# A change to a kernel

A Trainium2 kernel in raw Bass. Each change is traced through the code before it is run; then its result is given, and at the end why.

## The kernel

This version passes the check below. Parts that the changes do not touch are left out, as marked.

~~~python
from contextlib import ExitStack
import numpy as np
import concourse.bass as bass
from concourse import mybir
F32 = mybir.dt.float32
BF16 = mybir.dt.bfloat16
F32R = mybir.dt.float32r
ALU = mybir.AluOpType
ACT = mybir.ActivationFunctionType
AX = mybir.AxisListType
P = 128
B = 64
C = 128
BANK = 512
# ... lines 15 to 23 left out
NGRP = B // G
WIN = K0 + 1
WROWS = 16
JW = P // WROWS
# ... lines 28 to 30 left out
GX = G * CH0
def ge(eng, sem, value):
    if not isinstance(value, int) or value > 0:
        eng.wait_ge(sem, value)
def mark(eng, sem):
    eng.sem_inc(sem, 1)
# ... lines 37 to 59 left out
class Weights:
    def __init__(self, area, sem):
        self.place = {}
        for entries, at in ((MLP_KEPT, 0), (MLP_RAW, size(MLP_KEPT)), (LATER, size(MLP_KEPT))):
            for name, parts, shape in entries:
                n = int(np.prod(shape))
                v = area[0:parts, at:at + n]
                self.place[name] = v.rearrange("p (a b) -> p a b", b=shape[1]) if len(shape) == 2 else v
                at += n
# ... lines 69 to 83 left out
def conv_phase(nc, sem, d, wts, feat, spare):
    with ExitStack() as ph:
        def tmp(name, shape, dt=F32):
            return ph.enter_context(nc.sbuf_tensor("cv_" + name, shape, dt))
# ... lines 88 to 94 left out
        NX = GX // P
        sdx = tmp("sdx", [P, NX * JW])
        rcx = tmp("rcx", [P, NX * JW])
        rows = tmp("rows", [P, NX * JW, WROWS])
# ... lines 99 to 119 left out
        cols = tmp("cols", [P, 9])
# ... lines 121 to 125 left out
        NT = BANK // P
# ... lines 127 to 134 left out
        pv = ph.enter_context(nc.psum_tensor("pv", [P, NT], F32))
        pr = ph.enter_context(nc.psum_tensor("pr", [P, BANK], F32))
# ... lines 137 to 155 left out
        s_poolmark, s_pemark, s_spmark = sem("s_poolmark"), sem("s_pemark"), sem("s_spmark")
# ... lines 157 to 181 left out
        def prev(i, t):
            at = [x[0] for x in slots(i)].index(t)
            if at > 0:
                return (i,) + slots(i)[at - 1]
# ... lines 186 to 195 left out
        def first_after(i, t, at):
            return t == min(x[0] for x in slots(i) if x[0] >= at)
# ... lines 198 to 222 left out
        def _(sp):
            sp.dma_start(xw[0][:, :], d["x"][:, 0, :]).then_inc(s_x, 16)
            for t, n in ((w0, "w0"), (wmask, "wmask"), (ident, "ident"), (cols, "cols"), (n0bw, "n0bw"),
# ... lines 226 to 233 left out
            with sp.Fori(0, NGRP // 2 - 1) as pair:
                for u in range(2):
                    sp.wait_ge(s_split, pair * 2 + (u + 1))
                    mark(sp, s_spmark)
# ... lines 238 to 240 left out
        def _(pool):
            def edges0(m, buf):
                pool.wait_ge(s_a0free, (m + 1) * NQ)
                mark(pool, s_poolmark)
# ... lines 245 to 247 left out
                for to, at in ((0, 4), (1, 3)):
                    pool.tensor_copy(h[:, :, to, 0:1], h[:, :, at, 0:1]).then_inc(s_halo0, 1)
                for to, at in ((e, e - 2), (e + 1, e - 3)):
                    pool.tensor_copy(h[:, :, to, M - 1:M], h[:, :, at, M - 1:M]).then_inc(s_halo0, 1)
            def edges(i, t, kind, part):
                pool.wait_ge(s_lo, n12_of(i, t))
                mark(pool, s_poolmark)
# ... lines 255 to 262 left out
            def spread(g):
# ... lines 264 to 266 left out
                mark(pool, s_poolmark)
                pool.tensor_copy(rows[:, :, 0:WROWS - 1], rcx[:, :].unsqueeze(2).broadcast_to((P, NX * JW, WROWS - 1))).then_inc(s_rows, 1)
            def split(g, u):
# ... lines 270 to 272 left out
                mark(pool, s_poolmark)
                pool.tensor_copy(xs[u][:, HI, :], xw[u][:, :]).then_inc(s_xhi, 1)
                pool.wait_ge(s_xhi, g + 1)
                mark(pool, s_poolmark)
# ... lines 277 to 288 left out
            pool.memset(rows[:, :, WROWS - 1:WROWS], 1.0)
# ... lines 290 to 297 left out
        def _(pe):
# ... lines 299 to 302 left out
            pe.matmul(pa[:, 2, 0:3], onesm[:, :], cols[:, 0:3], start=True, stop=True).then_inc(s_pprep, 1)
            def stat_z(g, u, sets):
                pe.wait_ge(s_x, (g + 1) * 16)
                if sets is not None:
# ... lines 307 to 310 left out
            def stat_v(g, sets):
                pe.wait_ge(s_zused, g + 1)
                if sets is not None:
# ... lines 314 to 317 left out
            def stat_t(g, sets):
                pe.wait_ge(s_rows, g + 1)
                if sets is not None:
                    pe.wait_ge(s_a0free, sets)
                mark(pe, s_pemark)
                for x in range(NX):
                    m = pe.transpose(pa[:, x // NT, (x % NT) * P:(x % NT + 1) * P],
                                     rows[:, x * JW:(x + 1) * JW, :].rearrange("p j r -> p (j r)"), ident[:, :])
                m.then_inc(s_tr, 1)
            def conv0(m, gp, s):
                x = xs[gp][:, :, s * CH0:(s + 1) * CH0]
# ... lines 329 to 338 left out
            def var(n, b):
# ... lines 340 to 342 left out
                for x in range(NT):
                    m = pe.matmul(pv[:, x:x + 1], sq[b][:, x * P:(x + 1) * P], vcol[:, :], start=True, stop=True)
# ... lines 345 to 350 left out
            def tile(i, u, t, kind, part, var_at=None, spread_at=None):
# ... lines 352 to 364 left out
                for at in range(total):
                    if at == var_at and prev(i, t):
                        var(n - 1, 1 - b)
                    if at == spread_at and prev(i, t):
                        spread(n - 1)
                    (a, c), k = PASSES[at // taps[kind]], at % taps[kind]
                    m = pe.matmul(pc[:, b, :], ws[:, a, first_tap[kind] + k, :], src[k][:, c], start=(at == 0), stop=(at == total - 1))
# ... lines 372 to 419 left out
        def _(act):
# ... lines 421 to 434 left out
            def deviation(n):
# ... lines 436 to 438 left out
                act.activation(sd[:, :], pv[:, :], ACT.Sqrt, bias=epsc[:, 0:1]).then_inc(s_sd, 1)
            def relu(i, t, kind, part, n, b):
# ... lines 441 to 443 left out
                act.activation(part_of(kind, part, HI), shaped(kind, yn[b][:, :]), ACT.Relu,
                               bias=cols[:, COL[kind][1]:COL[kind][1] + 1]).then_inc(s_relu, 1)
# ... lines 446 to 473 left out
        def _(dve):
# ... lines 475 to 492 left out
            dve.tensor_tensor(bc[:, :], cols[:, 0:3], pa[:, 2, 0:3], ALU.subtract)
# ... lines 494 to 524 left out
            def normalise(i, t, kind, part, n, b):
# ... lines 526 to 530 left out
                dve.scalar_tensor_tensor(yn[b][:, :], y[b][:, :], cols[:, g:g + 1], pr[:, :], ALU.mult,
                                         ALU.mult).then_inc(s_yn, 1)
            def finish(i, t, kind, part, n, b):
                dve.wait_ge(s_yn, n)
                bias = cols[:, COL[kind][1]:COL[kind][1] + 1]
# ... lines 536 to 598 left out
def mlp_phase(nc, sem, d, wts, feat, imp):
# ... lines 600 to 603 left out
    NT = B * T // BANK
    BT = BANK // T
    with ExitStack() as ph:
        def tmp(name, shape, dt=F32):
            return ph.enter_context(nc.sbuf_tensor("ml_" + name, shape, dt))
        w1, w2, w3, b12, b3 = (wts["mlp_" + n] for n in ("w1", "w2", "w3", "b12", "b3"))
# ... lines 610 to 619 left out
        p3 = ph.enter_context(nc.psum_tensor("ml_p3", [P, B], F32))
# ... lines 621 to 664 left out
        def _(act):
# ... lines 666 to 681 left out
            act.activation(imp[:, :], p3[:, :], ACT.Sigmoid, bias=b3[:, 0:1]).then_inc(s_sig, 1)
# ... lines 683 to 718 left out
def pool_phase(nc, sem, wts, feat, imp, tok):
    NB = BANK // TN
    NT = B // NB
    with ExitStack() as ph:
        def tmp(name, shape, dt=F32):
            return ph.enter_context(nc.sbuf_tensor("po_" + name, shape, dt))
        ident, upto, before, centre, iota, gb = (wts[n] for n in ("ident", "upto", "before", "centre", "iota", "n4"))
        one = tmp("one", [P, P])
        epsc = tmp("epsc", [P, 1])
        rsum = tmp("rsum", [P, B])
        cs = tmp("cs", [P, 2, B])
        share = [tmp(f"share{i}", [P, NB, TN]) for i in range(2)]
        wm = [tmp(f"wm{i}", [P, NB, TN]) for i in range(2)]
        XB = BANK // P
# ... lines 733 to 740 left out
        py = ph.enter_context(nc.psum_tensor("po_py", [P, 2, BANK], F32))
        pv = ph.enter_context(nc.psum_tensor("po_pv", [P, XB], F32))
        pr = ph.enter_context(nc.psum_tensor("po_pr", [P, BANK], F32))
# ... lines 744 to 769 left out
        def _(pe):
            wts.wait(pe)
            pe.wait_ge(s_imp, 1)
            pe.matmul(pr[:, 0:B], one[:, :], imp[:, :], start=True, stop=True).then_inc(s_sum, 1)
            pe.wait_ge(s_imp, 3)
            pe.matmul(pp[:, 0:B], upto[:, :], imp[:, :], start=True, stop=True)
            pe.matmul(pp[:, B:2 * B], before[:, :], imp[:, :], start=True, stop=True).then_inc(s_sum, 1)
            def body(it, r, has):
# ... lines 778 to 782 left out
                if has(3):
                    ge(pe, s_sq, j - 2)
                    ge(pe, s_dev, j - 3)
                    for x in range(XB):
                        m = pe.matmul(pv[:, x:x + 1], sq[1 - r][:, x * P:(x + 1) * P], vcol[:, :], start=True, stop=True)
# ... lines 788 to 808 left out
        def _(act):
            wts.wait(act)
            def body(it, r, has):
# ... lines 812 to 817 left out
                if has(3):
                    act.wait_ge(s_var, j - 2)
                    ge(act, s_diag, j - 3)
                    act.activation(sd[:, :], pv[:, :], ACT.Sqrt, bias=epsc[:, 0:1]).then_inc(s_dev, 1)
                if has(4):
# ... lines 823 to 825 left out
                    act.activation(dst, yn[r][:, :].rearrange("p (b n) -> p b n", n=TN), ACT.Relu, bias=gb[:, 1:2],
                                   scale=gb[:, 0:1]).then_inc(s_relu, 1)
# ... lines 828 to 834 left out
        def _(dve):
# ... lines 836 to 840 left out
            dve.reciprocal(rsum[:, :], pr[:, 0:B]).then_inc(s_imp, 1)
# ... lines 842 to 845 left out
            dve.tensor_copy(cs[:, :, :], pp[:, 0:2 * B].rearrange("p (a b) -> p a b", a=2)).then_inc(s_rec, 1)
# ... lines 847 to 874 left out
def layernorm(dve, act, s_v, s_a, count, x, out, work, stat, groups, width, eps):
# ... lines 876 to 890 left out
    def scalar():
# ... lines 892 to 894 left out
        act.activation(stat[:, 1, 0:groups], stat[:, 1, 0:groups], ACT.Sqrt, bias=eps, scale=1.0 / width).then_inc(s_a, 1)
    return vector, scalar
D = TN
H1, R1 = 8, 32
NH, NE, DH = 4, 4, 16
def norm_phase(nc, sem, name, tok, xn):
    with ExitStack() as ph:
        work = ph.enter_context(nc.sbuf_tensor(name + "_work", [P, B, D], F32))
        stat = ph.enter_context(nc.sbuf_tensor(name + "_stat", [P, 2, B], F32))
# ... lines 904 to 906 left out
        v, a = layernorm(nc.vector, nc.scalar, s_v, s_a, 0, tok[:, :, :], xn[:, :, 0:D], work[:, :, :], stat, B, D, epsc[:, 0:1])
# ... lines 908 to 916 left out
def attn_phase(nc, sem, wts, xn, tok):
    GB = BANK // P
    NG = B // GB
    HB = P // R1
    HG = H1 // HB
    QP = 1 + 2 * HG
    SCALE = 1.0 / float(np.sqrt(D))
    with ExitStack() as ph:
        def tmp(name, shape, dt=F32):
            return ph.enter_context(nc.sbuf_tensor("at_" + name, shape, dt))
        def bank(name, shape):
            return ph.enter_context(nc.psum_tensor("at_" + name, shape, F32))
# ... lines 929 to 932 left out
        kT = [tmp(f"kT{i}", [P, HG, HB, BANK]) for i in range(2)]
        mx = tmp("mx", [P, 2, H1])
        ex = [tmp(f"ex{i}", [P, HG, HB, P]) for i in range(2)]
        exT = [tmp(f"exT{i}", [P, HG, HB, P]) for i in range(2)]
# ... lines 937 to 939 left out
        pS = bank("pS", [P, HG, BANK])
        pT = bank("pT", [P, HG, BANK])
        pO = bank("pO", [P, HG, BANK])
        pM = bank("pM", [P, BANK])
        pR = bank("pR", [P, D])
        s_zero, s_xs, s_q, s_qev = (sem("at_" + n) for n in ("zero", "xs", "q", "qev"))
        s_pemark, s_poolmark = sem("at_pemark"), sem("at_poolmark")
        s_s, s_max, s_sub, s_exp, s_t, s_ev = (sem("at_" + n) for n in ("s", "max", "sub", "exp", "t", "ev"))
        s_pv, s_rs, s_ctx, s_ct, s_cev, s_pr, s_add = (sem("at_" + n) for n in ("pv", "rs", "ctx", "ct", "cev", "pr", "add"))
        PIECES = {(0, 1): 0, (1, 0): 1, (1, 1): 2, (2, 1): 3, (3, 0): 4}
        block = ph.enter_context(nc.Block())
        def before(it, r, slot):
            g = it * 2 + r // GB
            if isinstance(g, int) and g >= NG - 1:
                return QP * NG
            return (g + 1) * QP + sum(1 for at in PIECES if at < (r % GB, slot))
        def piece_at(it, r, slot):
            g = it * 2 + r // GB
            if isinstance(g, int) and g >= NG - 1:
                return None
            return PIECES.get((r % GB, slot))
        @block.gpsimd
        def _(pool):
            pool.tensor_copy(xs[:, :, :], xn[:, 0:GB, 0:D]).then_inc(s_xs, 1)
            with pool.Fori(1, NG) as g:
                pool.wait_ge(s_q, g * QP - (QP - 1))
                mark(pool, s_poolmark)
                pool.tensor_copy(xs[:, :, :], xn[:, bass.ds(g * GB, GB), 0:D]).then_inc(s_xs, 1)
        @block.tensor
        def _(pe):
            wts.wait(pe)
            def piece(g, k):
                if k == 0:
                    pe.wait_ge(s_xs, g + 1)
                    ge(pe, s_qev, g * QP)
                    mark(pe, s_pemark)
                    for b in range(GB):
                        m = pe.transpose(pM[0:D, b * P:(b + 1) * P], xs[:, b, :], ident[:, :])
                else:
                    pe.wait_ge(s_qev, g * QP + k)
                    m = pe.matmul(pM[:, :], wqk[:, k - 1, :], xT[:, :], start=True, stop=True)
                m.then_inc(s_q, 1)
            for k in range(QP):
                piece(0, k)
            def body(it, r, has):
                j, g, b4, gp = it * 8 + r, it * 2 + r // GB, r % GB, r // GB
                cols = slice(b4 * P, b4 * P + P)
                for hg in range(HG):
                    if has(0):
                        if b4 == 0 and hg == 0:
                            pe.wait_ge(s_qev, (g + 1) * QP)
                        ge(pe, s_sub, j * HG + (hg - 1))
                        pe.matmul(pS[:, hg, :], qT[gp][:, hg, cols], kT[gp][:, hg, :, cols],
                                  start=True, stop=True).then_inc(s_s, 1)
                    if has(1):
                        pe.wait_ge(s_exp, j * HG + (hg - 1))
# ... lines 996 to 999 left out
                    if hg == 0 and has(3):
                        pe.wait_ge(s_ctx, j - 2)
                        pe.wait_ge(s_qev, before(it, r, 0))
# ... lines 1003 to 1005 left out
                    if hg == 0 and has(2):
# ... lines 1007 to 1010 left out
                        for h in range(H1):
                            at = (h % HB) * (D + 1)
                            m = pe.matmul(pO[:, h // HB, at:at + D + 1], exT[r % 2][:, h // HB, h % HB, :], rhs,
                                          start=True, stop=True)
                        m.then_inc(s_pv, 1)
                    if has(0) and piece_at(it, r, hg) is not None:
                        ge(pe, s_cev, j - 2)
                        piece(g + 1, piece_at(it, r, hg))
# ... lines 1019 to 1024 left out
            steps(pe, B, 3, 8, body)
        @block.scalar
        def _(act):
            def take(g, k, gp):
                act.wait_ge(s_q, g * QP + (k + 1))
                if k == 0:
                    act.activation(xT[:, :], pM[0:D, :], ACT.Copy).then_inc(s_qev, 1)
                elif k <= HG:
                    act.activation(qT[gp][:, k - 1, :], pM[:, :], ACT.Copy).then_inc(s_qev, 1)
                else:
                    if isinstance(g, int) and g == 0:
                        act.wait_ge(s_zero, 1)
                    for i in range(HB):
                        rows = slice(R1 * i, R1 * i + R1)
                        m = act.activation(kT[gp][rows, k - 1 - HG, i, :], pM[rows, :], ACT.Copy)
                    m.then_inc(s_qev, 1)
            for k in range(QP):
                take(0, k, 0)
            act.wait_ge(s_zero, 2)
            def exp(j, hg, buf):
                act.wait_ge(s_sub, j * HG + (hg + 1))
                e = ex[buf][:, hg, :, :]
                act.activation(e, e, ACT.Exp, scale=SCALE).then_inc(s_exp, 1)
            def body(it, r, has):
                j, g, gp = it * 8 + r, it * 2 + r // GB, r // GB
                for hg in range(HG):
                    if has(1):
# ... lines 1052 to 1054 left out
                        ge(act, s_pv, j - 2)
                        act.activation(exT[1 - r % 2][:, hg, :, :], pT[:, hg, :].rearrange("p (i t) -> p i t", i=HB),
# ... lines 1057 to 1061 left out
                    if has(0) and hg == 1:
                        exp(j, 0, r % 2)
                    if has(0) and piece_at(it, r, hg) is not None:
                        take(g + 1, piece_at(it, r, hg), 1 - gp)
            steps(act, B, 3, 8, body)
        @block.vector
        def _(dve):
            for i in range(2):
                dve.memset(kT[i][:, :, :, :], 0.0).then_inc(s_zero, 1)
            def body(it, r, has):
                j = it * 8 + r
                for hg in range(HG):
                    if has(0):
                        dve.wait_ge(s_s, j * HG + (hg + 1))
                        sc = pS[:, hg, :].rearrange("p (i u) -> p i u", i=HB)
                        m = mx[:, r % 2, HB * hg:HB * (hg + 1)]
                        dve.tensor_reduce(m, sc, AX.X, ALU.max).then_inc(s_max, 1)
                        dve.wait_ge(s_max, j * HG + (hg + 1))
                        ge(dve, s_t, j * HG + (hg - 3))
                        dve.tensor_tensor(ex[r % 2][:, hg, :, :], sc, m.unsqueeze(2).broadcast_to((P, HB, P)),
                                          ALU.subtract).then_inc(s_sub, 1)
                    if hg == 0 and has(2):
                        dve.wait_ge(s_pv, j - 1)
                        o = pO[:, :, 0:HB * (D + 1)].rearrange("p h (i e) -> p h i e", i=HB)
                        q = rs[:, r % 2, :].rearrange("p (h i) -> p h i", h=HG)
                        dve.reciprocal(q, o[:, :, :, D:D + 1].rearrange("p h i e -> p h (i e)")).then_inc(s_rs, 1)
                        dve.wait_ge(s_rs, j - 1)
                        ge(dve, s_ct, j - 3)
                        dve.tensor_tensor(cx[r % 2][:, :, :].rearrange("p (h i) e -> p h i e", h=HG), o[:, :, :, 0:D],
                                          q.unsqueeze(3).broadcast_to((P, HG, HB, D)), ALU.mult).then_inc(s_ctx, 1)
                    if hg == 1 and has(3):
                        dve.wait_ge(s_pr, j - 2)
                        b = j - 3
                        t = tok[:, b, :] if isinstance(b, int) else tok[:, bass.ds(b, 1), :].rearrange("p a n -> p (a n)")
                        dve.tensor_tensor(t, t, pR[:, :], ALU.add).then_inc(s_add, 1)
            steps(dve, B, 3, 8, body)
def mix_phase(nc, sem, wts, xn, fx):
    GB = BANK // P
    NG = B // GB
    QP = 8
# ... lines 1102 to 1108 stand in the diff
        def tmp(name, shape, dt=F32):
            return ph.enter_context(nc.sbuf_tensor("mx_" + name, shape, dt))
        def bank(name, shape):
            return ph.enter_context(nc.psum_tensor("mx_" + name, shape, F32))
        ident, causal, hlw, hlbc, hlb = (wts[n] for n in ("ident", "causal", "hlw", "hlb_col", "hlb"))
        wqk, wv, selg, gateb = (wts[n] for n in ("ffq", "ffv", "selg", "gateb"))
        lng, lnb = wts["lng"], wts["lnb"]
        ident4 = tmp("ident4", [P, NE, P], BF16)
        causal4 = tmp("causal4", [P, NE, P], BF16)
        xs = tmp("xs", [P, GB, D])
        xT, sxT = tmp("xT", [D, BANK]), tmp("sxT", [P, BANK])
        qT = [tmp(f"qT{i}", [P, NE, BANK]) for i in range(2)]
        kT = [tmp(f"kT{i}", [P, BANK]) for i in range(2)]
        v1 = [tmp(f"v1_{i}", [P, GB, P]) for i in range(2)]
# ... lines 1123 to 1129 stand in the diff
        rs, gl = tmp("rs", [P, GB * NE, NH]), tmp("gl", [P, GB * NE, NH * NE])
        lg, wg = tmp("lg", [P, GB, NH * NE]), tmp("wg", [P, GB * NE, NH])
        top, tot = tmp("top", [P, GR]), tmp("tot", [P, GR])
        prod, half = tmp("prod", [P, GB, NE, D]), tmp("half", [P, GB, 2, D])
        fg, sqs = tmp("fg", [P, GB, D]), tmp("sqs", [P, GB, D])
        mean, istd = tmp("mean", [P, GR]), tmp("istd", [P, GR])
        resid, epsc = tmp("resid", [P, D]), tmp("epsc", [P, 1])
        pS = bank("pS", [P, NH, BANK])
        pT = bank("pT", [P, NE, P])
        pO = bank("pO", [P, BANK])
        pG = bank("pG", [P, BANK])
        pM = bank("pM", [P, BANK])
# ... lines 1142 to 1148 stand in the diff
        block = ph.enter_context(nc.Block())
        def piece_at(it, r, slot):
            g = it * 2 + r // GB
            if isinstance(g, int) and g >= NG - 1:
                return None
            return 2 * (r % GB) + slot
        def earlier(it, r, by):
            return it * 2 + (r - by) // GB, (r - by) // GB % 2, (r - by) % GB
        def group_at(it, r, has, lag):
            if not has(lag) or (r - lag) % GB:
                return None
            return it * 2 + (r - lag) // GB, (r - lag) // GB % 2
        def bound(v, top):
            return min(v, top) if isinstance(v, int) else v
        @block.gpsimd
        def _(pool):
            pool.tensor_copy(xs[:, :, :], xn[:, 0:GB, 0:D]).then_inc(s_xs, 1)
            def mixture(g, gp):
                pool.wait_ge(s_c, g * LINKS + 10)
                mark(pool, s_poolmark)
                pool.tensor_tensor(prod[:, :, :, :].rearrange("p b e (n d) -> p (b e) n d", d=DH),
                                   raw[gp][:, :, 0:D].rearrange("p k (n d) -> p k n d", d=DH),
                                   wg[:, :, :].unsqueeze(3).broadcast_to((P, GB * NE, NH, DH)), ALU.mult).then_inc(s_prod, 1)
                pool.wait_ge(s_prod, g + 1)
                mark(pool, s_poolmark)
                pool.tensor_tensor(half[:, :, :, :], prod[:, :, 0:2, :], prod[:, :, 2:4, :], ALU.add).then_inc(s_half, 1)
                pool.wait_ge(s_half, 2 * g + 1)
                mark(pool, s_poolmark)
                pool.tensor_tensor(half[:, :, 0, :], half[:, :, 0, :], half[:, :, 1, :], ALU.add).then_inc(s_half, 1)
                pool.wait_ge(s_half, 2 * g + 2)
                mark(pool, s_poolmark)
                pool.tensor_tensor(fg[:, :, :], half[:, :, 0, :], resid[:, :].unsqueeze(1).broadcast_to((P, GB, D)), ALU.add).then_inc(s_fg, 1)
            def body(it, r, has):
                g = it * 2 + r // GB
                if has(0) and r % GB == 0 and piece_at(it, r, 0) is not None:
                    pool.wait_ge(s_q, g * QP + 1)
                    mark(pool, s_poolmark)
# ... lines 1186 to 1192 stand in the diff
        @block.tensor
        def _(pe):
            wts.wait(pe)
            pe.wait_ge(s_prep, 2)
            def piece(g, k, gp):
                if k == KX:
                    pe.wait_ge(s_xs, g + 1)
                    ge(pe, s_qev, g * QP)
                    mark(pe, s_pemark)
                    for b in range(GB):
                        m = pe.transpose(pM[0:D, b * P:(b + 1) * P], xs[:, b, :], ident[:, :])
                else:
                    pe.wait_ge(s_qev, g * QP + k)
                    mark(pe, s_pemark)
                    if k == KSX:
                        m = pe.matmul(pM[:, :], hlw[:, :], xT[:, :], start=True, stop=True)
                    elif k == KV:
                        for b in range(GB):
                            m = pe.matmul(pM[:, b * P:(b + 1) * P], sxT[:, b * P:(b + 1) * P], wv[:, :], start=True, stop=True)
                    else:
                        m = pe.matmul(pM[:, :], wqk[:, NE if k == KK else k - KQ, :], sxT[:, :], start=True, stop=True)
                m.then_inc(s_q, 1)
            piece(0, KX, 0)
            pe.wait_ge(s_qev, 1)
            for n in range(NH):
                m = pe.matmul(pM[:, n * DH:(n + 1) * DH], xT[:, n * P:(n + 1) * P], hlw[:, n * HP:n * HP + DH], start=True, stop=True)
            m.then_inc(s_res, 1)
            pe.wait_ge(s_resid, 1)
            for k in range(1, QP):
                piece(0, k, 0)
            def scores(it, r):
                j, g, b4, gp = it * 8 + r, it * 2 + r // GB, r % GB, r // GB
                cols = slice(b4 * P, b4 * P + P)
                for n in range(NH):
                    if n % 2 == 0:
                        ge(pe, s_exp, 2 * j - 3 + n // 2)
                    pe.matmul(pS[:, n, :], ident4[:, 0, :], causal4[:, :, :].rearrange("p e t -> p (e t)"), start=True, stop=False)
                if b4 == 0:
                    pe.wait_ge(s_qev, g * QP + KV)
                for e in range(NE):
                    for n in range(NH):
                        rows = slice(n * HP, (n + 1) * HP)
                        m = pe.matmul(pS[:, n, e * P:(e + 1) * P], qT[gp][rows, e, cols], kT[gp][rows, cols],
                                      start=False, stop=(e == NE - 1))
                m.then_inc(s_s, 1)
            def scores_T(it, r):
# ... lines 1239 to 1265 stand in the diff
                if has(1):
                    scores_T(it, r)
                if has(0):
                    pe.wait_ge(s_max, 2 * j + 2)
# ... lines 1270 to 1278 stand in the diff
                if has(0) and piece_at(it, r, 1) is not None:
                    piece(g + 1, piece_at(it, r, 1), 1 - gp)
            steps(pe, B, LAG, 8, body)
        @block.scalar
        def _(act):
            wts.wait(act)
            def take(g, k, gp):
                act.wait_ge(s_q, g * QP + (k + 1))
                if k == KX:
                    act.activation(xT[:, :], pM[0:D, :], ACT.Copy).then_inc(s_qev, 1)
                elif k == KSX:
                    ge(act, s_msk, g)
                    act.activation(sxT[:, :], pM[:, :], ACT.Identity, bias=hlbc[:, 0:1]).then_inc(s_qev, 1)
                else:
                    dst = kT[gp][:, :] if k == KK else v1[gp][:, :, :].rearrange("p b n -> p (b n)") if k == KV else qT[gp][:, k - KQ, :]
                    act.activation(dst, pM[:, :], ACT.Copy).then_inc(s_qev, 1)
            for k in range(QP):
# ... lines 1296 to 1306 stand in the diff
                if has(0) and piece_at(it, r, 0) is not None:
                    take(g + 1, piece_at(it, r, 0), 1 - gp)
                if has(1):
# ... lines 1310 to 1326 stand in the diff
            steps(act, B, LAG, 8, body)
        @block.vector
        def _(dve):
            wts.wait(dve)
            blocks = (P, NE, P)
            dve.tensor_copy(ident4[:, :, :], ident[:, :].unsqueeze(1).broadcast_to(blocks)).then_inc(s_prep, 1)
            dve.tensor_copy(causal4[:, :, :], causal[:, :].unsqueeze(1).broadcast_to(blocks)).then_inc(s_prep, 1)
            dve.memset(mx[:, :, :], 0.0).then_inc(s_prep, 1)
            dve.memset(epsc[:, :], 1e-8)
            dve.wait_ge(s_prep, 3)
            dve.wait_ge(s_res, 1)
            dve.tensor_tensor(resid[:, :], pM[:, 0:D], hlb[:, :], ALU.add).then_inc(s_resid, 1)
            def zeros(g, gp):
                dve.wait_ge(s_qev, g * QP + KSX + 1)
                ge(dve, s_om, (g - 1) * GB)
                dve.tensor_scalar(mskT[gp][:, :], sxT[:, :], 0.0, None, ALU.not_equal).then_inc(s_msk, 1)
            zeros(0, 0)
            lv = lg[:, :, :].rearrange("p b (n f) -> p (b n) f", n=NH)
            fv = fg[:, :, :].rearrange("p b (n d) -> p (b n) d", d=DH)
            sv = sqs[:, :, :].rearrange("p b (n d) -> p (b n) d", d=DH)
            def link(g, k, ins):
                ins.then_inc(s_c, 1)
                dve.wait_ge(s_c, g * LINKS + k)
            def over(a, width):
                return a[:, :].unsqueeze(2).broadcast_to((P, GR, width))
            def logits(g, gp):
                dve.wait_ge(s_raw, (g + 1) * GB)
                link(g, 1, dve.reciprocal(rs[:, :, :], raw[gp][:, :, D:D + NH]))
                link(g, 2, dve.tensor_tensor(gl[:, :, :].rearrange("p k (n f) -> p k n f", n=NH),
                                             raw[gp][:, :, D + NH:WG].rearrange("p k (n f) -> p k n f", n=NH),
                                             rs[:, :, :].unsqueeze(3).broadcast_to((P, GB * NE, NH, NE)), ALU.mult))
                link(g, 3, dve.tensor_reduce(lg[:, :, :], gl[:, :, :].rearrange("p (b e) k -> p b k e", e=NE), AX.X, ALU.add))
                link(g, 4, dve.tensor_tensor(lg[:, :, :], lg[:, :, :], gateb[:, :].unsqueeze(1).broadcast_to((P, GB, NH * NE)), ALU.add))
                link(g, 5, dve.tensor_reduce(top[:, :], lv, AX.X, ALU.max))
                link(g, 6, dve.tensor_tensor(lv, lv, over(top, NE), ALU.subtract))
            def gates(g, gp):
                dve.wait_ge(s_e, g + 1)
                link(g, 7, dve.tensor_reduce(tot[:, :], lv, AX.X, ALU.add))
                link(g, 8, dve.reciprocal(tot[:, :], tot[:, :]))
                link(g, 9, dve.tensor_tensor(lv, lv, over(tot, NE), ALU.mult))
                link(g, 10, dve.tensor_tensor(wg[:, :, :].rearrange("p (b e) n -> p b e n", e=NE),
                                              lg[:, :, :].rearrange("p b (n e) -> p b e n", n=NH),
                                              rs[:, :, :].rearrange("p (b e) n -> p b e n", e=NE), ALU.mult))
            def centred(g, gp):
                dve.wait_ge(s_fg, g + 1)
                link(g, 11, dve.tensor_reduce(mean[:, :], fv, AX.X, ALU.add))
                link(g, 12, dve.tensor_scalar(mean[:, :], mean[:, :], 1.0 / DH, None, ALU.mult))
                link(g, 13, dve.tensor_tensor(fv, fv, over(mean, DH), ALU.subtract))
            def spread_of(g, gp):
                dve.wait_ge(s_sqs, g + 1)
                link(g, 14, dve.tensor_reduce(istd[:, :], sv, AX.X, ALU.add))
            def scaled(g, gp):
                dve.wait_ge(s_std, g + 1)
                link(g, 15, dve.reciprocal(istd[:, :], istd[:, :]))
                link(g, 16, dve.tensor_tensor(fv, fv, over(istd, DH), ALU.mult))
                link(g, 17, dve.tensor_tensor(fv, fv, lng.unsqueeze(1).broadcast_to((P, GR, DH)), ALU.mult))
                b = g * GB
                dst = fx[:, b:b + GB, 0:D] if isinstance(b, int) else fx[:, bass.ds(b, GB), 0:D]
                link(g, 18, dve.tensor_tensor(dst.rearrange("p b (n d) -> p b n d", d=DH), fg[:, :, :].rearrange("p b (n d) -> p b n d", d=DH),
                                              lnb.unsqueeze(1).unsqueeze(1).broadcast_to((P, GB, NH, DH)), ALU.add))
            def body(it, r, has):
                j, gp = it * 8 + r, r // GB
                cols = slice(r % GB * P, r % GB * P + P)
                def on(lag, work):
                    at = group_at(it, r, has, lag)
                    if at:
                        work(*at)
                if has(0):
                    dve.wait_ge(s_s, j + 1)
                    for p in range(2):
# ... lines 1397 to 1416 stand in the diff
    shape = (P, B * NH, DH)
    v = x.rearrange("p b (n d) -> p (b n) d", d=DH)
    return (lambda dve: dve.tensor_tensor(v, v, g[:, :].unsqueeze(1).broadcast_to(shape), ALU.mult),
            lambda dve: dve.tensor_tensor(v, v, b[:, :].unsqueeze(1).broadcast_to(shape), ALU.add))
def token_phase(nc, sem, name, wts, src, out, two, dram=None):
    GB = BANK // P
    NT = B // GB
    WO = D if two else NH
    with ExitStack() as ph:
        def tmp(n, shape):
            return ph.enter_context(nc.sbuf_tensor(name + n, shape, F32))
        def bank(n, shape):
            return ph.enter_context(nc.psum_tensor(name + n, shape, F32))
        ident, wa, ba, wb = wts["ident"], wts["fc1"], wts["fc1b"], wts["fc2" if two else "fgate"]
        bb = wts["fc2b"]
        GR = GB * NH
        mean = tmp("mean", [P, GR])
        hid = tmp("hid", [P, GB, D])
        lg = [tmp(f"lg{i}", [P, GB, NH]) for i in range(2)]
        top, tot = tmp("top", [P, GB]), tmp("tot", [P, GB])
        xs, fT, msk, hr, hT = ([tmp(f"{n}{i}", [P if n == "xs" else D, GB * D if n == "xs" else BANK]) for i in range(2)]
                               for n in ("xs", "fT", "msk", "hr", "hT"))
        pX, pH, pY = bank("pX", [D, 2, BANK]), bank("pH", [D, 2, BANK]), bank("pY", [P, 2, BANK])
        s_xs, s_t, s_fT, s_msk, s_h, s_hr, s_hT, s_y, s_out = (
            sem(name + n) for n in ("xs", "t", "fTs", "msks", "h", "hrs", "hTs", "y", "out"))
        block = ph.enter_context(nc.Block())
        s_pemark, s_poolmark = sem(name + "pemark"), sem(name + "poolmark")
        rhs_in, s_in = (hT, s_hT) if two else (fT, s_fT)
        s_c = sem(name + "c")
        s_top, s_e, s_tok, s_dma = sem(name + "top"), sem(name + "e"), sem(name + "tok"), sem(name + "dma")
        DEEP = 2
        LAG = 2 if two else 1
        if not two:
            @block.sync
            def _(sp):
                rows = dram.rearrange("b c n -> c b n")
                for j in range(NT):
                    sp.wait_ge(s_tok, j + 1)
                    sp.dma_start(rows[:, j * GB:(j + 1) * GB, :], out[:, j * GB:(j + 1) * GB, :]).then_inc(s_dma, 16)
                sp.wait_ge(s_dma, 16 * NT)
        @block.gpsimd
        def _(pool):
            def body(it, r, has):
                j = it * 2 + r
                if has(0):
                    ge(pool, s_t, j - 1)
                    mark(pool, s_poolmark)
# ... lines 1464 to 1468 left out
        def _(pe):
            wts.wait(pe)
            def body(it, r, has):
                j = it * 2 + r
                if has(0):
                    pe.wait_ge(s_xs, j + 1)
                    ge(pe, s_fT, j - 1)
                    mark(pe, s_pemark)
# ... lines 1477 to 1479 left out
                if two and has(1):
                    pe.wait_ge(s_fT, j)
                    ge(pe, s_hr, j - 2)
                    mark(pe, s_pemark)
                    pe.matmul(pH[:, 1 - r, :], wa[:, :], fT[1 - r][:, :], start=True, stop=True).then_inc(s_h, 1)
                if has(LAG):
                    u = (r - LAG) % 2
                    pe.wait_ge(s_in, j - (LAG - 1))
                    ge(pe, s_out, j - (LAG + 1))
# ... lines 1489 to 1494 left out
        def _(act):
            wts.wait(act)
            def body(it, r, has):
# ... lines 1498 to 1510 left out
                if not two and has(1):
                    act.wait_ge(s_out, j)
                    act.activation(lg[1 - r][:, :, :], lg[1 - r][:, :, :], ACT.Exp).then_inc(s_e, 1)
            steps(act, NT, DEEP, 2, body)
        @block.vector
        def _(dve):
            wts.wait(dve)
            def body(it, r, has):
# ... lines 1519 to 1528 left out
                def at(t, lag):
# ... lines 1530 to 1534 left out
                if two and has(2):
                    dve.wait_ge(s_y, j - 1)
                    h, x, done = hid[:, :, :], at(src, 2), (j - 2) * 5
                    hv = h.rearrange("p b (n d) -> p b n d", d=DH)
                    ov = at(out, 2).rearrange("p b (n d) -> p b n d", d=DH)
# ... lines 1540 to 1555 left out
                if not two and has(2):
                    dve.wait_ge(s_e, j - 1)
                    e, done = lg[r][:, :, :], (j - 2) * 4
                    x, t = at(src, 2), at(out, 2)
# ... lines 1560 to 1566 left out
def hidden_phase(nc, sem, wts, hx):
    GR = B * NH
    with ExitStack() as ph:
        def tmp(name, shape):
            return ph.enter_context(nc.sbuf_tensor("hi_" + name, shape, F32))
        epsc = tmp("eps", [P, 1])
        work = tmp("work", [P, B, D])
# ... lines 1574 to 1578 left out
        HALF = GR // 2
        @block.scalar
        def _(act):
            for i in range(2):
                rows = slice(i * HALF, (i + 1) * HALF)
                act.activation(wv[:, rows, :], hv[:, rows, :], ACT.Square).then_inc(s_a, 1)
            act.wait_ge(s_c, 3)
            act.activation(istd[:, :], istd[:, :], ACT.Sqrt, bias=epsc[:, 0:1], scale=1.0 / DH).then_inc(s_a, 1)
        @block.vector
        def _(dve):
            wts.wait(dve)
            dve.memset(epsc[:, :], 1e-8).then_inc(s_c, 1)
            for i in range(2):
                rows = slice(i * HALF, (i + 1) * HALF)
                dve.wait_ge(s_a, i + 1)
                dve.tensor_reduce(istd[:, rows], wv[:, rows, :], AX.X, ALU.add).then_inc(s_c, 1)
# ... lines 1595 to 1603 left out
def ffn_all(nc, sem, wts, tok, out):
    with ExitStack() as ph:
        def buf(name, shape):
            return ph.enter_context(nc.sbuf_tensor("f_" + name, shape, F32))
        xn = buf("xn", [P, B, D])
        sxs = buf("sxs", [P, B, D])
# ... lines 1610 to 1614 left out
def window_layout(x):
    xp = np.pad(x[:, 0, :], ((0, 0), (PAD0, PAD0)), mode="reflect")
    rows = np.zeros((P, NGRP, GX), dtype=x.dtype)
    for j in range(JW):
        for k in range(K0):
            first = j * S0 + k
            v = xp[:, first:first + JW * S0 * (CH0 - 1) + 1:JW * S0]
            v = v.reshape(B, L3, CH0 // L3).transpose(0, 2, 1)
            rows[WROWS * j + k] = v.reshape(NGRP, GX)
        rows[WROWS * j + K0] = 1.0
        rows[WROWS * j + ONE] = 1.0
    return rows
# ... lines 1627 to 1640 left out
def host_inputs(a):
# ... lines 1642 to 1644 left out
    out = {
# ... lines 1646 to 1652 left out
        "cols": np.stack([tok[n] for n in ("conv1_b", "conv2_b", "conv3_b", "n1_w", "n1_b", "n2_w", "n2_b",
# ... lines 1654 to 1679 left out
    at = np.arange(D) // DH * 32 + np.arange(D) % DH
    one = np.arange(NH) * 32 + DH
    out["hlw"] = np.zeros((D, P), dtype=f32)
    out["hlw"][:, at] = ffn["hl_w"].transpose(2, 0, 1).reshape(D, D)
    out["hlb_col"] = np.zeros((P, 1), dtype=f32)
    out["hlb_col"][at, 0] = ffn["hl_b"].reshape(D)
    out["hlb_col"][one, 0] = 1.0
    out["hlb"] = ffn["hl_b"].reshape(D)
    qk = np.zeros((P, NE + 1, P), dtype=f32)
    v = np.zeros((P, P), dtype=f32)
    v[one, one] = 1.0
    selg = np.zeros((P, NE, D + NH + NH * NE), dtype=f32)
    selg[at, :, np.arange(D)] = 1.0
    selg[one, :, D + np.arange(NH)] = 1.0
    for n in range(NH):
        rows = slice(32 * n, 32 * n + DH)
        for e in range(NE):
            qk[rows, e, rows] = ffn["wq"][n, e].T
            first = D + NH + n * NE
            selg[rows, e, first:first + NE] = ffn["gate_w"][n, :, e * DH:(e + 1) * DH].T
        qk[rows, NE, rows] = ffn["wk"][n].T
        qk[one[n], NE, one[n]] = -1.0
        v[rows, rows] = ffn["wv"][n].T
    out["ffq"], out["ffv"], out["selg"] = qk, v, selg
    out["gateb"] = ffn["gate_b"].reshape(NH * NE)
# ... lines 1705 to 1711 left out
def audio_tower(nc, d, out):
    with ExitStack() as ctx:
        marks = {}
        def sem(name):
            for engine in ("pemark", "poolmark", "spmark"):
                if name.endswith(engine):
                    if engine not in marks:
                        marks[engine] = ctx.enter_context(nc.semaphore(engine))
                    return marks[engine]
            return ctx.enter_context(nc.semaphore(name))
        tok = ctx.enter_context(nc.sbuf_tensor("tok", [P, B, TN], F32))
        area = ctx.enter_context(nc.sbuf_tensor("weights", [P, size(MLP_KEPT) + max(size(MLP_RAW), size(LATER))], F32))
        wts = Weights(area, sem)
        with ExitStack() as ph:
            feat = ph.enter_context(nc.sbuf_tensor("feat", [P, B * T], F32))
            imp = ph.enter_context(nc.sbuf_tensor("imp", [P, B], F32))
# ... lines 1728 to 1730 left out
        with ExitStack() as ph:
            xn = ph.enter_context(nc.sbuf_tensor("xn", [P, B, TN + 1], F32))
# ... lines 1733 to 1735 left out
def kernel(**inputs):
# ... lines 1737 to 1744 left out
    out = nc.dram_tensor("out", (B, C, TN), F32, kind="ExternalOutput").ap()
# ... lines 1746 to 1748 left out
~~~

## The check

Each version is built for the chip and then run in the instruction-level simulator with its race detector on. The run must end, and the outputs must be finite and agree with the reference within bounds. A version can fail by a data race, a semaphore race, a deadlock, NaN or inf, wrong values, a read of memory that it has not written, or a refusal by the build. The simulator fills memory that was never written with NaN and refuses most reads of bytes that still belong to an earlier tile.

## Change 1, to the kernel above

~~~diff
--- before.py
+++ after.py
@@ -1102,7 +1102,7 @@
     KX, KSX, KK, KQ, KV = 0, 1, 2, 3, 7
     HP = 32
     WG = D + NH + NH * NE
-    LAG = 7
+    LAG = 8
     SCALE = float(np.sqrt(DH))
     LINKS = 18
     with ExitStack() as ph:
@@ -1123,7 +1123,7 @@
         mskT = [tmp(f"mskT{i}", [P, BANK]) for i in range(2)]
         mx = tmp("mx", [P, NE, P])
         qA = tmp("qA", [P, NE, P])
-        exT = tmp("exT", [P, NH, BANK])
+        exT = [tmp(f"exT{i}", [P, NH, BANK]) for i in range(2)]
         om = tmp("om", [P, NE, P])
         raw = [tmp(f"raw{i}", [P, GB * NE, WG]) for i in range(2)]
         GR = GB * NH
@@ -1142,7 +1142,7 @@
         s_prep, s_xs, s_q, s_qev = (sem("mx_" + n) for n in ("prep", "xs", "q", "qev"))
         s_res, s_resid, s_msk = (sem("mx_" + n) for n in ("res", "resid", "msk"))
         s_s, s_max, s_t, s_qa, s_sT, s_exp = (sem("mx_" + n) for n in ("s", "max", "t", "qa", "sT", "exp"))
-        s_pv, s_om, s_gl, s_raw = (sem("mx_" + n) for n in ("pv", "om", "gl", "raw"))
+        s_mk, s_pv, s_om, s_gl, s_raw = (sem("mx_" + n) for n in ("mk", "pv", "om", "gl", "raw"))
         s_pemark, s_poolmark = sem("mx_pemark"), sem("mx_poolmark")
         s_c, s_e, s_sqs, s_std = (sem("mx_" + n) for n in ("c", "e", "sqs", "std"))
         s_prod, s_half, s_fg = (sem("mx_" + n) for n in ("prod", "half", "fg"))
@@ -1186,7 +1186,14 @@
                     b = (g + 1) * GB
                     src = xn[:, b:b + GB, 0:D] if isinstance(b, int) else xn[:, bass.ds(b, GB), 0:D]
                     pool.tensor_copy(xs[:, :, :], src).then_inc(s_xs, 1)
-                late = group_at(it, r, has, 7)
+                if has(1):
+                    j = it * 8 + r
+                    for p in range(2):
+                        x = exT[(r - 1) % 2][:, 2 * p:2 * p + 2, :].rearrange("p n (e s) -> p (n e) s", e=NE)
+                        pool.wait_ge(s_exp, 2 * j - 1 + p)
+                        mark(pool, s_poolmark)
+                        pool.affine_select(x, x, [[0, 2 * NE], [1, P]], ALU.is_ge, 0.0, base=0, channel_multiplier=-1).then_inc(s_mk, 1)
+                late = group_at(it, r, has, 8)
                 if late:
                     mixture(*late)
             steps(pool, B, LAG, 8, body)
@@ -1239,27 +1246,25 @@
                 g, gp, b4 = earlier(it, r, 1)
                 j = it * 8 + r
                 cols = slice(b4 * P, b4 * P + P)
-                for n in range(NH):
-                    if n % 2 == 0:
-                        pe.wait_ge(s_max, bound(2 * j + n // 2 + 1, 2 * B))
-                    pe.matmul(pS[:, n, :], causal4[:, 0, :], ident4[:, :, :].rearrange("p e s -> p (e s)"), start=True, stop=False)
+                pe.wait_ge(s_max, bound(2 * j + 2, 2 * B))
                 pe.wait_ge(s_qa, j)
                 for n in range(NH):
                     rows = slice(n * HP, (n + 1) * HP)
-                    m = pe.matmul(pS[:, n, :], kT[gp][rows, cols], qA[rows, :, :].rearrange("p e s -> p (e s)"), start=False, stop=True)
+                    m = pe.matmul(pS[:, n, :], kT[gp][rows, cols], qA[rows, :, :].rearrange("p e s -> p (e s)"), start=True, stop=True)
                 m.then_inc(s_sT, 1)
             def body(it, r, has):
                 j, g, gp = it * 8 + r, it * 2 + r // GB, r // GB
                 if has(0):
                     scores(it, r)
-                if has(2):
-                    g2, gp2, b2 = earlier(it, r, 2)
-                    if b2 == 0:
-                        pe.wait_ge(s_qev, g2 * QP + QP)
-                    pe.wait_ge(s_exp, 2 * j - 2)
-                    ge(pe, s_om, j - 2)
+                if has(3):
+                    g3, gp3, b3 = earlier(it, r, 3)
+                    if b3 == 0:
+                        pe.wait_ge(s_qev, g3 * QP + QP)
+                    pe.wait_ge(s_mk, 2 * j - 4)
+                    ge(pe, s_om, j - 3)
                     for n in range(NH):
-                        m = pe.matmul(pO[n * HP:(n + 1) * HP, :], v1[gp2][:, b2, n * HP:(n + 1) * HP], exT[:, n, :], start=True, stop=True)
+                        m = pe.matmul(pO[n * HP:(n + 1) * HP, :], v1[gp3][:, b3, n * HP:(n + 1) * HP], exT[(r - 3) % 2][:, n, :],
+                                      start=True, stop=True)
                     m.then_inc(s_pv, 1)
                 if has(0) and piece_at(it, r, 0) is not None:
                     piece(g + 1, piece_at(it, r, 0), 1 - gp)
@@ -1270,9 +1275,9 @@
                     for e in range(NE):
                         m = pe.transpose(pT[:, e, :], mx[:, e, :], ident[:, :])
                     m.then_inc(s_t, 1)
-                if has(2):
-                    pe.wait_ge(s_om, j - 1)
-                    ge(pe, s_raw, j - 2)
+                if has(3):
+                    pe.wait_ge(s_om, j - 2)
+                    ge(pe, s_raw, j - 3)
                     for e in range(NE):
                         m = pe.matmul(pG[:, e * WG:(e + 1) * WG], om[:, e, :], selg[:, e, :], start=True, stop=True)
                     m.then_inc(s_gl, 1)
@@ -1296,11 +1301,11 @@
                 take(0, k, 0)
             def body(it, r, has):
                 j, g, gp = it * 8 + r, it * 2 + r // GB, r // GB
-                at = group_at(it, r, has, 7)
+                at = group_at(it, r, has, 8)
                 if at:
                     act.wait_ge(s_c, at[0] * LINKS + 6)
                     act.activation(lg[:, :, :], lg[:, :, :], ACT.Exp).then_inc(s_e, 1)
-                at = group_at(it, r, has, 9)
+                at = group_at(it, r, has, 10)
                 if at:
                     act.wait_ge(s_c, at[0] * LINKS + 13)
                     act.activation(sqs[:, :, :], fg[:, :, :], ACT.Square).then_inc(s_sqs, 1)
@@ -1310,17 +1315,17 @@
                     act.wait_ge(s_sT, j)
                     for p in range(2):
                         ns = slice(2 * p, 2 * p + 2)
-                        act.activation(exT[:, ns, :], pS[:, ns, :], ACT.Exp, scale=SCALE).then_inc(s_exp, 1)
-                if has(2):
-                    g2, gp2, b2 = earlier(it, r, 2)
-                    act.wait_ge(s_gl, j - 1)
+                        act.activation(exT[(r - 1) % 2][:, ns, :], pS[:, ns, :], ACT.Exp, scale=SCALE).then_inc(s_exp, 1)
+                if has(3):
+                    g2, gp2, b2 = earlier(it, r, 3)
+                    act.wait_ge(s_gl, j - 2)
                     if b2 == 0:
                         ge(act, s_prod, g2 - 1)
                     act.activation(raw[gp2][:, b2 * NE:(b2 + 1) * NE, :], pG[:, 0:NE * WG].rearrange("p (e w) -> p e w", e=NE),
                                    ACT.Copy).then_inc(s_raw, 1)
                 if has(0) and piece_at(it, r, 1) is not None:
                     take(g + 1, piece_at(it, r, 1), 1 - gp)
-                at = group_at(it, r, has, 9)
+                at = group_at(it, r, has, 10)
                 if at:
                     act.wait_ge(s_c, at[0] * LINKS + 14)
                     act.activation(istd[:, :], istd[:, :], ACT.Sqrt, bias=epsc[:, 0:1], scale=1.0 / DH).then_inc(s_std, 1)
@@ -1397,20 +1402,20 @@
                         ns = slice(2 * p, 2 * p + 2)
                         dve.tensor_reduce(mx[:, :, :].rearrange("p e (n c) -> p n e c", c=HP)[:, ns, :, DH],
                                           pS[:, ns, :].rearrange("p n (e t) -> p n e t", e=NE), AX.X, ALU.max).then_inc(s_max, 1)
-                if has(2):
-                    g2, gp2, b2 = earlier(it, r, 2)
-                    dve.wait_ge(s_pv, j - 1)
+                if has(3):
+                    g2, gp2, b2 = earlier(it, r, 3)
+                    dve.wait_ge(s_pv, j - 2)
                     dve.tensor_tensor(om[:, :, :], pO[:, :].rearrange("p (e s) -> p e s", e=NE),
                                       mskT[gp2][:, b2 * P:(b2 + 1) * P].unsqueeze(1).broadcast_to(blocks), ALU.mult).then_inc(s_om, 1)
-                on(10, scaled)
-                on(6, logits)
-                on(7, gates)
-                on(9, spread_of)
+                on(11, scaled)
+                on(7, logits)
+                on(8, gates)
+                on(10, spread_of)
                 if has(0):
                     dve.wait_ge(s_t, j + 1)
                     dve.tensor_tensor(qA[:, :, :], qT[gp][:, :, cols], pT[:, :, :], ALU.add).then_inc(s_qa, 1)
-                on(8, centred)
-                if has(0) and r % GB == 1 and piece_at(it, r, 0) is not None:
+                on(9, centred)
+                if has(0) and r % GB == 2 and piece_at(it, r, 0) is not None:
                     zeros(it * 2 + r // GB + 1, 1 - gp)
             steps(dve, B, LAG, 8, body)
 def gain_bias(x, g, b):
~~~

### Trace

1. Hunks in order.
 - `LAG = 7` becomes 8, the drain depth handed to `steps`.
 - `exT` becomes two tiles of [P, 4, 512] fp32.
 - New semaphore `s_mk`.
 - Pool gains two `affine_select` per item on `exT`; `mixture` moves from lag 7 to 8.
 - PE: `scores_T` loses the causal matmuls on `pS`, and its score matmuls take `start=True`. PV and the `pG` matmuls move from lag 2 to 3; PV waits on `s_mk`.
 - ACT: gate Exp goes to lag 8, Square and Sqrt to lag 10, exp writes `exT[(r - 1) % 2]`, raw copy goes to lag 3.
 - DVE: `om` goes to lag 3, group work moves one lag later, and `zeros` moves from r%4 = 1 to 2.

2. Does LAG = 8 cover the deepest lag? The last group starts at item 60; `on(11, scaled)` runs at j = 71 = 64 + 8 - 1. Formerly it was 60 + 10 = 70 = 64 + 7 - 1. The body of `steps` is left out, but `steps(act, NT, DEEP, 2, body)` already uses a lag equal to the unroll. In the second group of eight, lag 11 first matches at r = 3, j = 11, group 0; lag 8 at r = 0, j = 8; lags 9 and 10 at j = 9 and 10. None falls on a negative group there. In the first eight only lag 7 (r = 7) matches.

3. Mask meaning. In `scores_T`, `kT[gp][rows, cols]` is stationary, so the partition is key t and the free index is (e, s) with s the query. `[[0, 2 * NE], [1, P]]` with `channel_multiplier=-1` gives s - t; `is_ge` keeps s >= t and fills 0 elsewhere. `scores` used `causal` with partition s, and the removed block used its transpose, so keeping s >= t matches if `causal` blocks t > s, as the name says (its data is left out). The view `p n (e s) -> p (n e) s` is [128, 8, 128]: the pattern's 8 x 128. The operand is SBUF fp32, so Pool does not touch PSUM.

4. Is `start=True` right without the mask matmul? Each n has its own bank `pS[:, n, :]`, 512 fp32, written by one matmul. The Trainium skill's PSUM page says the first matmul of a group clears the bank's bits and overwrites, so nothing stale is added. The rows for head n differ per matmul but so do the banks.

5. Mask counts. Exp of item j-1 ends its halves at s_exp = 2j-1 and 2j; Pool waits `2 * j - 1 + p`. j = 1: 1, 2. j = 64: 127, 128. PE at j waits `s_mk` 2j-4 for item j-3: j = 3 gives 2 (item 0 done), j = 66 gives 128, the total of 64 items. Closed.

6. Is an `exT` tile overwritten while in use? Exp at ACT trip j writes item j-1 over item j-3. ACT waits `s_sT` >= j, set by `scores_T` at PE trip j, which is issued after PV of item j-3 in the same trip. The Trainium skill's TensorE page says matmuls complete in program order, so PV has finished; PV had waited on `s_mk`, so the mask of j-3 has finished too. Parity: item j-3 uses (r-3)%2, exp of j-1 uses (r-1)%2, equal; eight is even, so trips join. Every byte of the tile is written by the two exp halves before Pool reads it.

7. `pS` reuse. `scores(j)` still waits `2 * j - 3 + n // 2`, the exps of item j-2. `scores_T` waits `bound(2 * j + 2, 2 * B)` before its first write: both maxima of item j; at j = 64 it is 128. It covers all that the removed per-half waits did. `qA` of j-1: `s_qa` >= j. DVE rewrites `qA` after s_t j+1, whose transposes follow `scores_T`.

8. `pO`, `om`, `pG`. PV of j-3 waits s_om >= j-3, so om of j-4 has read `pO`. DVE waits s_pv >= j-2. PE waits s_om >= j-2 before `pG`, and s_raw >= j-3 for its previous copy. ACT waits s_gl >= j-2. At j = 3 these are 0, 1, 1, 0, 1; at j = 66: 63, 64, 64, 63, 64. DVE rewriting `om` at j+1 waits PV of j-2, issued after the `pG` matmuls of trip j. Closed.

9. Does `zeros` still free `mskT`? At trip 4g+2, `zeros(g+1)` waits `s_om` >= 4g, meaning om of item 4g-1, performed at DVE trip 4g+2 and earlier in that trip. At r = 1 this would have hung; r = 2 suits lag 3. It also needs sxT(g+1), taken at ACT trip 4g, and the next overwrite of sxT waits `s_msk`.

10. Group buffers. v1 of group g is last read by PV of 4g+3 at PE trip 4g+6; its replacement is piece KV at trip 4g+7, after it in PE order. raw[gp] is rewritten for group g+2 at ACT trip 4g+11, waiting s_prod >= g+1, given by Pool at 4g+8. `scaled(g)` and `logits(g+1)` both fall at DVE trip 4g+11, with `on(11` first, so links 18g+18 precede 18(g+1)+1. `fg` for g+1 follows link 10 of g+1, hence after link 18 of g.

11. Could Pool now stall a cycle? Pool trip 4g+8: xs load, mask of 4g+7, then `mixture(g)`. The mask needs ACT trip 4g+8, PE trip 4g+8, qA of DVE trip 4g+7 and maxima of DVE trip 4g+8. Gates at DVE trip 4g+8 need the ACT Exp at the start of that trip, which needs link 6 from DVE trip 4g+7. Logits there need raw of 4g+3, copied at ACT trip 4g+6. `centred` needs the mixture only at 4g+9; Square and spread are at 4g+10, Sqrt at its end, `scaled` at 4g+11. PV at trip j needs Pool trip j-2 only. No backward edge.

12. Values. The future scores are no longer masked before Exp, and the subtracted maximum covers only past keys. With scale 4, could Exp reach inf? Selected entries are replaced by 0.0, not multiplied in the usual meaning of select, so inf would not pass to PV; but an inf in `exT` in between could itself count. It needs a score gap above about 22 before scaling. The weights' sizes are left out, so this stays open as a risk, not a finding.

13. Space. `exT` adds 8192 bytes; the mix tiles sum to about 80 KB, with `tok` and `xn` at about 33 KB. The rest cannot be totalled; growth is small against 208 KiB. One semaphore is added.

14. The riskiest access is the exp overwrite of `exT`, closed by `act.wait_ge(s_sT, j)` after PV in PE order. The remaining doubt is overflow of unmasked Exp. The forecast is a pass.

Verdict before the run: it passes the check (chance of passing: 80 in 100).

### Result

The version failed with a data race.

~~~text
PsumBankConflict: PSUM bank conflict (core 0): PE WRITE(mx_pS) and the earlier Activation READ(mx_pS) both use PSUM bank 0, partitions 0-31, and nothing orders them: the earlier instruction is Activation instruction #1608 and engine PE is only synchronized with Activation instructions through #1607.
Prior Instruction I-11591 : ACT Activation wait:S[mx_sT]>=63 out=[dt.float32@mx_exT0_set:[[2048, 128], [1, 1024]]] in=[dt.float32@mx_pS_set:[[2048, 128], [1, 1024]], 0, 4, 0] func=ActivationFunctionType.Exp  update:S[mx_exp]++1
Current Instruction I-11142 :  PE Matmult wait:S[mx_qa]>=64 out=[dt.float32@mx_pS_set:[[2048, 128], [1, 512]]] in=[dt.float32@mx_qA_set:[[512, 32], [1, 512]], dt.float32@mx_kT1_set+384:[[512, 32], [1, 128]]] start_tensor_calc=True stop_tensor_calc=True tile_size=(32, 128) tile_position=(0, 0) 
~~~

## Trying a fix

The current instruction is PE's first score matmul in `scores_T` at j = 64: it waits `mx_qa` >= 64 and writes `pS` bank 0. The earlier Activation, waiting `mx_sT` >= 63, is the first exp half of item 62, raising `s_exp` to 125. For j below 64, `scores(it, r)` waits `s_exp` up to 2j - 2 first. At j = 64 it does not run. The old PV waited `2 * j - 2` = 126; the changed one waits `s_mk` >= 124, which reaches only item 61. `s_max` >= 128 counts DVE reads, not exps. A repair must order each exp half of item 62 before the first write to the banks of `pS` that it reads. A wait in `scores_T` does so; returning it to PV would tie the order to unrelated work. The other printed drain waits show no such gap.

~~~diff
--- before.py
+++ after.py
@@ -1247,4 +1247,5 @@
                 j = it * 8 + r
                 cols = slice(b4 * P, b4 * P + P)
+                ge(pe, s_exp, 2 * j - 2)
                 pe.wait_ge(s_max, bound(2 * j + 2, 2 * B))
                 pe.wait_ge(s_qa, j)
~~~

At j = 64 PE now waits for 126, both exp halves of item 62, before it writes any bank of `pS`. At j = 1 the count is 0 and `ge` emits nothing. In other trips `scores` has already waited for that count, so no new dependency arises. ACT gives 126 at trip 63 from `s_sT` >= 63, so no cycle forms. Unmasked Exp overflow and the new Pool `affine_select` remain as risks that the race may have hidden. Chance of passing: 88 in 100.

The patched version passed the check.

The run confirms that the missing order was after ACT's reads of `pS`; the patched version was not run on a chip. The added wait cures the fault and keeps the whole change. It adds no order at j up to 63, where `scores` has already waited for that count. The body of `steps` is left out, so that `scores` is not called at j = 64 is inferred from its arguments; the message, whose instruction waits `mx_qa` >= 64, agrees. The pass also shows that unmasked Exp and `affine_select` hold on the check's inputs, not that Exp is safe for all inputs.

## Why change 1 failed

The rule is in the Trainium skill's PSUM page: TensorE writing and ScalarE reading one bank and quadrant together raise `PSUM_COLLISION` and can corrupt the read. Before the change, PV stood ahead of `scores_T` with `pe.wait_ge(s_exp, 2 * j - 2)`, which protected `pS` in the drain too. A chip is exposed if the two overlap, and the write may also replace scores not yet read.

The trace in hindsight. Step 7 went wrong. It says "`scores(j)` still waits `2 * j - 3 + n // 2`" and then, of the maxima wait, "It covers all that the removed per-half waits did." The second sentence is true of the removed waits, which were on `s_max` alone. The fault is that the step left the order after ACT's reads of `pS` to `scores(j)` in every trip, but the call under `if has(0):` is last made at `j = 63`.

The diff showed the loss: `pe.wait_ge(s_exp, 2 * j - 2)` in the PV block was deleted. Step 5 counted its replacement, `s_mk` 2j-4, only for the mask and `exT`. No step asked what else the old wait protected.

Step 14 therefore ranked the wrong access as riskiest.

To carry over. When a semaphore wait is removed, lowered or moved, as when its consumer moves to a later lag, list every later instruction on its engine that the old wait also ordered. Check that some other wait still gives each order that is needed, in every trip, including the drain trips where a stage that repeats the wait is no longer issued.
